# A change to a kernel

A Trainium2 kernel in Tile for eight cores. Each change is traced through the code before it is run; then its result is given, and at the end why.

## The inputs

From the reference program:

~~~python
kernel_name = 'mk_adaln_d1_jaxref_r4_b4c9d0'
~~~

The reference program's inputs, by name, type and shape, before any split over the cores:

~~~text
L0_attn_x: bfloat16 [1, 4096, 256]
L0_attn_Wq: bfloat16 [256, 256]
L0_attn_bq: bfloat16 [256]
L0_attn_Wk: bfloat16 [256, 256]
L0_attn_bk: bfloat16 [256]
L0_attn_Wv: bfloat16 [256, 256]
L0_attn_bv: bfloat16 [256]
L0_attn_Wo: bfloat16 [256, 256]
L0_attn_bo: bfloat16 [256]
L0_ffn_gate_w: bfloat16 [256, 8]
L0_ffn_gate_b: bfloat16 [8]
L0_ffn_W1: bfloat16 [8, 256, 1024]
L0_ffn_b1: bfloat16 [8, 1024]
L0_ffn_W2: bfloat16 [8, 1024, 256]
L0_ffn_b2: bfloat16 [8, 256]
L0_c: bfloat16 [1, 256]
L0_wmod: bfloat16 [256, 1536]
~~~

## The kernel

This version passes the check below.

~~~python
import concourse.bass as bass
import concourse.tile as tile
from concourse import mybir
from concourse.kernels.custom_comms.mesh import (
    tile_mesh_allgather_device,
    tile_mesh_alltoall_device,
)
from concourse.masks import make_identity
F32 = mybir.dt.float32
BF = mybir.dt.bfloat16
OP = mybir.AluOpType
AF = mybir.ActivationFunctionType
GROUPS = [list(range(8))]
ALL = ("core_a", "core_b", "hbm")
S, D, HD = 4096, 256, 16
NB = 8
E, FF = 8, 1024
SHIFT = 0.25
def input_shard_spec():
    return {
        "L0_attn_Wq": (None, ALL),
        "L0_attn_Wk": (None, ALL),
        "L0_attn_Wv": (None, ALL),
        "L0_attn_bq": (ALL,),
        "L0_attn_bk": (ALL,),
    }
def kernel(tc: tile.TileContext, ins: dict, outs: list) -> None:
    nc = tc.nc
    x = ins["L0_attn_x"]
    out = outs[0]
    pid = nc.sync.partition_id()
    from contextlib import ExitStack
    with ExitStack() as es:
        cst = es.enter_context(tc.sbuf_pool(name="cst", bufs=1))
        wrk = es.enter_context(tc.sbuf_pool(name="wrk", bufs=2))
        ppool = es.enter_context(tc.sbuf_pool(name="ppool", bufs=4))
        post = es.enter_context(tc.sbuf_pool(name="post", bufs=2))
        ps_s = es.enter_context(tc.psum_pool(name="ps_s", bufs=2))
        ps_o = es.enter_context(tc.psum_pool(name="ps_o", bufs=1))
        ps_m = es.enter_context(tc.psum_pool(name="ps_m", bufs=2))
        ps_y = es.enter_context(tc.psum_pool(name="ps_y", bufs=1))
        xt = []
        for b in range(NB):
            t = cst.tile([128, 4, D], BF, name=f"xt{b}")
            nc.sync.dma_start(out=t[:], in_=x[0, b * 512:(b + 1) * 512, :].rearrange("(t p) d -> p t d", p=128))
            xt.append(t)
            if b == 0:
                c_col = cst.tile([128, 2], BF, name="c_col")
                nc.scalar.dma_start(out=c_col[:], in_=ins["L0_c"][0, :].rearrange("(k p) -> p k", p=128))
                wmod = cst.tile([128, 2, 1536], BF, name="wmod")
                nc.scalar.dma_start(out=wmod[:], in_=ins["L0_wmod"].rearrange("(k p) n -> p k n", p=128))
                wqkv = cst.tile([128, 3, 2, 32], BF, name="wqkv")
                for i, n in enumerate(("Wq", "Wk", "Wv")):
                    nc.gpsimd.dma_start(out=wqkv[:, i], in_=ins["L0_attn_" + n].rearrange("(k p) n -> p k n", p=128))
                bq_col = cst.tile([128, 1], BF, name="bq_col")
                bk_col = cst.tile([128, 1], BF, name="bk_col")
                for t_, n in ((bq_col, "bq"), (bk_col, "bk")):
                    for g in range(4):
                        for s in range(2):
                            h = g % 2
                            nc.gpsimd.dma_start(
                                out=t_[32 * g + 16 * s:32 * g + 16 * s + 16, :],
                                in_=ins["L0_attn_" + n][16 * h:16 * h + 16].rearrange("(p o) -> p o", o=1))
        wo = cst.tile([128, 2, D], BF, name="wo")
        nc.scalar.dma_start(out=wo[:], in_=ins["L0_attn_Wo"].rearrange("(k p) n -> p k n", p=128))
        bv_col = cst.tile([128, 2], BF, name="bv_col")
        nc.scalar.dma_start(out=bv_col[:], in_=ins["L0_attn_bv"].rearrange("(k p) -> p k", p=128))
        bo_bc = cst.tile([128, D], BF, name="bo_bc")
        nc.scalar.dma_start(out=bo_bc[:], in_=ins["L0_attn_bo"].rearrange("(o n) -> o n", o=1).to_broadcast([128, D]))
        gw = cst.tile([128, 2, E], BF, name="gw")
        nc.scalar.dma_start(out=gw[:], in_=ins["L0_ffn_gate_w"].rearrange("(k p) n -> p k n", p=128))
        gb_bc = cst.tile([128, E], BF, name="gb_bc")
        nc.scalar.dma_start(out=gb_bc[:], in_=ins["L0_ffn_gate_b"].rearrange("(o n) -> o n", o=1).to_broadcast([128, E]))
        b1r = cst.tile([64, 128], BF, name="b1r")
        nc.scalar.dma_start(out=b1r[:], in_=ins["L0_ffn_b1"].rearrange("e (f p) -> (e f) p", p=128))
        b2 = cst.tile([E, D], BF, name="b2")
        nc.scalar.dma_start(out=b2[:], in_=ins["L0_ffn_b2"][:, :])
        xown = cst.tile([128, 4, D], BF, name="xown")
        for j in range(4):
            nc.sync.dma_start(out=xown[:, j], in_=x[0, bass.ds(pid * 128 + j * 1024, 128), :])
        w1, w2 = [], []
        for e in range(E):
            a = cst.tile([128, 2, FF], BF, name=f"w1_{e}")
            nc.sync.dma_start(out=a[:], in_=ins["L0_ffn_W1"][e].rearrange("(k p) n -> p k n", p=128))
            w1.append(a)
            a = cst.tile([128, 8, D], BF, name=f"w2_{e}")
            nc.sync.dma_start(out=a[:], in_=ins["L0_ffn_W2"][e].rearrange("(f p) n -> p f n", p=128))
            w2.append(a)
        ident = cst.tile([128, 128], BF, name="ident")
        make_identity(nc, ident[:])
        zeros = cst.tile([128, 512], BF, name="zeros")
        nc.vector.memset(zeros[:], 0.0)
        mhalf = cst.tile([128, 4], F32, name="mhalf")
        nc.gpsimd.memset(mhalf[:], -0.5)
        rid = cst.tile([128, 1], mybir.dt.int32, name="rid")
        nc.gpsimd.iota(rid[:], pattern=[[0, 1]], base=0, channel_multiplier=1)
        rb = cst.tile([128, 1], mybir.dt.int32, name="rb")
        nc.vector.tensor_scalar(rb[:], rid[:], 16, None, OP.bitwise_and)
        notind = cst.tile([128, 1], F32, name="notind")
        nc.vector.tensor_scalar(notind[:], rb[:], 1.0 / 16.0, None, OP.mult)
        ind = cst.tile([128, 1], F32, name="ind")
        nc.vector.tensor_scalar(ind[:], notind[:], -1.0, 1.0, OP.mult, OP.add)
        bq = cst.tile([128, 1], F32, name="bq")
        nc.vector.tensor_copy(bq[:], bq_col[:])
        tb = cst.tile([128, 1], F32, name="tb")
        nc.vector.scalar_tensor_tensor(tb[:], bq[:], notind[:], ind[:], OP.mult, OP.add)
        kb = cst.tile([128, 1], F32, name="kb")
        nc.vector.tensor_tensor(kb[:], bk_col[:], ind[:], OP.mult)
        kb2 = cst.tile([128, 1], F32, name="kb2")
        nc.vector.scalar_tensor_tensor(kb2[:], notind[:], -SHIFT, kb[:], OP.mult, OP.add)
        wqd = cst.tile([128, 2, 4, 2, 16], BF, name="wqd")
        wkd = cst.tile([128, 2, 4, 2, 16], BF, name="wkd")
        nc.vector.memset(wkd[:], 0.0)
        for k in range(2):
            for g in range(2):
                sq = wqkv[:, 0, k, :].rearrange("p (h i) -> p h i", h=2)
                sk = wqkv[:, 1, k, :].rearrange("p (h i) -> p h i", h=2)
                for s in range(2):
                    nc.gpsimd.tensor_copy(wqd[:, k, 2 * g:2 * g + 2, s, :], sq)
                nc.gpsimd.tensor_copy(wkd[:, k, 2 * g:2 * g + 2, 0, :], sk)
        vaug = cst.tile([128, 32, 2, 17], BF, name="vaug")
        nc.gpsimd.memset(vaug[:, :, :, 16:17], 1.0)
        th = cst.tile([128, 2], F32, name="th")
        nc.scalar.activation(th[:], c_col[:], AF.Tanh, scale=0.5)
        sg = cst.tile([128, 2], F32, name="sg")
        nc.vector.tensor_scalar(sg[:], th[:], 0.5, 0.5, OP.mult, OP.add)
        sc_c = cst.tile([128, 2], BF, name="sc_c")
        nc.vector.tensor_tensor(sc_c[:], sg[:], c_col[:], OP.mult)
        sc_b = cst.tile([128, 2, 128], BF, name="sc_b")
        nc.vector.tensor_copy(sc_b[:], sc_c[:].unsqueeze(2).to_broadcast([128, 2, 128]))
        mps = ps_m.tile([128, 512], F32, name="mm", tag="mm")
        for vi, v in enumerate((0, 1, 3, 4)):
            for ch in range(2):
                col = 2 * vi + ch
                for k in range(2):
                    nc.tensor.matmul(mps[:, col:col + 1], wmod[:, k, 256 * v + 128 * ch:256 * v + 128 * ch + 128],
                                     sc_c[:, k:k + 1], start=(k == 0), stop=(k == 1))
        mcol = cst.tile([128, 4, 2], F32, name="mcol")
        nc.vector.tensor_copy(mcol[:].rearrange("p a b -> p (a b)"), mps[:, 0:8])
        for vi in (1, 3):
            nc.vector.tensor_scalar(mcol[:, vi], mcol[:, vi], 1.0, None, OP.add)
        sa, ca, sb, cb = (mcol[:, i] for i in range(4))
        gates = []
        def post_setup():
            for gi, v in enumerate((2, 5)):
                gps = ps_m.tile([128, 512], F32, name="mm", tag="mm")
                for k in range(2):
                    nc.tensor.matmul(gps[:, 0:D], sc_b[:, k, :], wmod[:, k, 256 * v:256 * v + 256],
                                     start=(k == 0), stop=(k == 1))
                graw = cst.tile([128, D], F32, name=f"graw{gi}")
                nc.vector.tensor_copy(graw[:], gps[:, 0:D])
                sgn = cst.tile([128, D], F32, name=f"sgn{gi}")
                nc.vector.tensor_scalar(sgn[:], graw[:], 0.0, 2.0, OP.is_ge, OP.mult)
                nc.vector.tensor_scalar(sgn[:], sgn[:], -1.0, None, OP.add)
                nc.vector.tensor_tensor(graw[:], graw[:], sgn[:], OP.mult)
                g_ = cst.tile([128, D], F32, name=f"g{gi}")
                nc.vector.scalar_tensor_tensor(g_[:], graw[:], 0.25, sgn[:], OP.max, OP.mult)
                gates.append(g_)
            ga = gates[0]
            bvb = cst.tile([128, 2, 128], BF, name="bvb")
            nc.vector.tensor_copy(bvb[:], bv_col[:].unsqueeze(2).to_broadcast([128, 2, 128]))
            bps = ps_m.tile([128, 512], F32, name="mm", tag="mm")
            for k in range(2):
                nc.tensor.matmul(bps[:, 0:D], bvb[:, k, :], wo[:, k, :], start=(k == 0), stop=(k == 1))
            boe = cst.tile([128, D], F32, name="boe")
            nc.vector.tensor_tensor(boe[:], bps[:, 0:D], bo_bc[:], OP.add)
            nc.vector.tensor_tensor(boe[:], boe[:], ga[:], OP.mult)
            wog = cst.tile([128, 2, D], BF, name="wog")
            for k in range(2):
                nc.vector.tensor_tensor(wog[:, k], wo[:, k], ga[:], OP.mult)
            xr = cst.tile([128, 4, D], F32, name="xr")
            for j in range(4):
                nc.gpsimd.tensor_tensor(xr[:, j], xown[:, j], boe[:], OP.add)
            b1ps = ps_m.tile([128, 64], BF, name="mm", tag="mm")
            nc.tensor.transpose(b1ps[:], b1r[:], ident[0:64, 0:64])
            b1c = cst.tile([128, 64], F32, name="b1c")
            nc.vector.tensor_copy(b1c[:], b1ps[:])
            return wog, xr, b1c
        hT = cst.tile([128, 2, S], BF, name="hT")
        QT, KT = [], []
        def qkv(b):
            mv = wrk.tile([128, 4, 2], F32, name="mv")
            for t in range(4):
                st = wrk.tile([128, 6], F32, name="st", bufs=4)
                nc.vector.bn_stats(st[:], xt[b][:, t, :])
                nc.vector.bn_aggr(mv[:, t, :], st[:])
            ve = wrk.tile([128, 4], F32, name="ve")
            nc.gpsimd.tensor_scalar(ve[:], mv[:, :, 1], 1.0, 1e-5, OP.mult, OP.add)
            rs = wrk.tile([128, 4], F32, name="rs")
            nc.gpsimd.tensor_tensor(rs[:], ve[:], mhalf[:], OP.pow)
            tp = ps_m.tile([128, 2, 4, 128], BF, name="tp", tag="mm")
            for t in range(4):
                hh = wrk.tile([128, D], BF, name="hh", bufs=4)
                nc.vector.tensor_scalar(hh[:], xt[b][:, t, :], mv[:, t, 0:1], rs[:, t:t + 1], OP.subtract, OP.mult)
                for k in range(2):
                    nc.tensor.transpose(tp[:, k, t, :], hh[:, 128 * k:128 * k + 128], ident[:])
            sl = slice(512 * b, 512 * b + 512)
            for k in range(2):
                nc.vector.tensor_scalar(hT[:, k, sl], tp[:, k].rearrange("p a b -> p (a b)"),
                                        ca[:, k:k + 1], sa[:, k:k + 1], OP.mult, OP.add)
            qp = ps_m.tile([128, 512], F32, name="mm", tag="mm")
            for k in range(2):
                nc.tensor.matmul(qp[:], wqd[:, k].rearrange("p a b c -> p (a b c)"), hT[:, k, sl], start=(k == 0), stop=(k == 1))
            qt_ = wrk.tile([128, 512], F32, name="qt_")
            nc.vector.tensor_scalar(qt_[:], qp[:], notind[:], tb[:], OP.mult, OP.add)
            q_ = cst.tile([128, 512], BF, name=f"QT{b}")
            nc.vector.scalar_tensor_tensor(q_[:], qp[:], bq[:], qt_[:], OP.add, OP.mult)
            QT.append(q_)
            kp = ps_m.tile([128, 512], F32, name="mm", tag="mm")
            for k in range(2):
                nc.tensor.matmul(kp[:], wkd[:, k].rearrange("p a b c -> p (a b c)"), hT[:, k, sl], start=(k == 0), stop=(k == 1))
            k_ = cst.tile([128, 512], BF, name=f"KT{b}")
            nc.vector.tensor_scalar(k_[:], kp[:], kb2[:], None, OP.add)
            KT.append(k_)
            vp = ps_m.tile([128, 4, 32], F32, name="vp", tag="mm")
            for t in range(4):
                for k in range(2):
                    nc.tensor.matmul(vp[:, t, :], hT[:, k, 512 * b + 128 * t:512 * b + 128 * t + 128], wqkv[:, 2, k, :],
                                     start=(k == 0), stop=(k == 1))
            nc.vector.tensor_copy(vaug[:, 4 * b:4 * b + 4, :, 0:16], vp[:].rearrange("p t (h i) -> p t h i", h=2))
        den = cst.tile([128, NB, 8], F32, name="den")
        def attention(b, send):
            o = ps_o.tile([128, 4, 2, 17], F32, name="o")
            nc.tensor.matmul(o[:].rearrange("p a b c -> p (a b c)"), zeros[:, 0:128], zeros[:, 0:136],
                             start=True, stop=False, skip_group_check=True)
            def kslice(g, j):
                return KT[j // 4][32 * g:32 * g + 32, 128 * (j % 4):128 * (j % 4) + 128]
            def run(width, segs):
                sp = ps_s.tile([128, 2, 512], F32, name="sp")
                for h in range(2):
                    for si, (c0, j, q0, nq, _) in enumerate(segs):
                        g = h + 2 * (segs[0][1] % 2)
                        nc.tensor.matmul(sp[:, h, c0:c0 + 128 * nq], kslice(g, j),
                                         QT[b][32 * g:32 * g + 32, 128 * q0:128 * (q0 + nq)],
                                         start=True, stop=True)
                p = ppool.tile([128, 2, 512], BF, name="p")
                nc.scalar.activation(p[:, :, 0:width], sp[:, :, 0:width], AF.Exp, scale=0.25)
                for (c0, j, q0, nq, masked) in segs:
                    if masked:
                        nc.gpsimd.affine_select(p[:, :, c0:c0 + 128], p[:, :, c0:c0 + 128],
                                                pattern=[[0, 2], [1, 128]], compare_op=OP.is_ge,
                                                fill=0.0, base=0, channel_multiplier=-1)
                for (c0, j, q0, nq, _) in segs:
                    for t in range(nq):
                        for h in range(2):
                            nc.tensor.matmul(o[:, q0 + t, h, :], p[:, h, c0 + 128 * t:c0 + 128 * t + 128],
                                             vaug[:, j, h, :], start=False, stop=False, skip_group_check=True)
            for j in range(4 * b + 2):
                run(512, [(0, j, 0, 4, j == 4 * b + 1)])
            if b < 7:
                run(512, [(0, 4 * b + 2, 1, 3, True), (384, 4 * b + 4, 3, 1, True)])
            else:
                run(384, [(0, 4 * b + 2, 1, 3, True)])
            run(256, [(0, 4 * b + 3, 2, 2, True)])
            ov = o[:].rearrange("p a b c -> p (a b) c")
            nc.vector.tensor_copy(den[:, b, :], ov[:, :, 16])
            rden = wrk.tile([128, 8], F32, name="rden")
            nc.vector.reciprocal(rden[:], den[:, b, :])
            nc.vector.tensor_tensor(
                send.rearrange("p t (h i) -> p (t h) i", h=2), ov[:, :, 0:16],
                rden[:].unsqueeze(2).to_broadcast([128, 8, 16]), OP.mult)
        def ln_stats(src, tag):
            st = post.tile([128, 6], F32, name="pst")
            nc.vector.bn_stats(st[:], src)
            mv = post.tile([128, 2], F32, name="pmv")
            nc.vector.bn_aggr(mv[:], st[:])
            ve = post.tile([128, 1], F32, name="pve")
            nc.gpsimd.tensor_scalar(ve[:], mv[:, 1:2], 1.0, 1e-5, OP.mult, OP.add)
            rs = post.tile([128, 1], F32, name="prs")
            nc.gpsimd.tensor_tensor(rs[:], ve[:], mhalf[:, 0:1], OP.pow)
            return mv, rs
        x2s, h2s, combs, b2ts = {}, {}, {}, {}
        def after(j, send):
            rec = post.tile([128, 8, 32], BF, name=f"rec{j}", bufs=1)
            tile_mesh_alltoall_device(tc, rec[:], send[:], replica_groups=GROUPS, stream="a2a")
            tp = ps_m.tile([128, 2, 128], BF, name="tp2", tag="mm")
            rv = rec[:].rearrange("p r f -> p (r f)")
            for k in range(2):
                nc.tensor.transpose(tp[:, k, :], rv[:, 128 * k:128 * k + 128], ident[:])
            aT = post.tile([128, 2, 128], BF, name="aT")
            nc.vector.tensor_copy(aT[:], tp[:])
            wp = ps_m.tile([128, 512], F32, name="mm", tag="mm")
            for k in range(2):
                nc.tensor.matmul(wp[:, 0:D], aT[:, k, :], wog[:, k, :], start=(k == 0), stop=(k == 1))
            x2 = post.tile([128, D], F32, name=f"x2_{j}", bufs=1)
            nc.vector.tensor_tensor(x2[:], wp[:, 0:D], xr[:, j], OP.add)
            mv, rs = ln_stats(x2[:], "p")
            h2 = post.tile([128, D], BF, name="h2")
            nc.vector.tensor_scalar(h2[:], x2[:], mv[:, 0:1], rs[:], OP.subtract, OP.mult)
            tp = ps_m.tile([128, 2, 128], BF, name="tp2", tag="mm")
            for k in range(2):
                nc.tensor.transpose(tp[:, k, :], h2[:, 128 * k:128 * k + 128], ident[:])
            h2T = post.tile([128, 2, 128], BF, name=f"h2T{j}", bufs=1)
            for k in range(2):
                nc.vector.tensor_scalar(h2T[:, k, :], tp[:, k, :], cb[:, k:k + 1], sb[:, k:k + 1], OP.mult, OP.add)
            gp = ps_m.tile([128, 512], F32, name="mm", tag="mm")
            for k in range(2):
                nc.tensor.matmul(gp[:, 0:E], h2T[:, k, :], gw[:, k, :], start=(k == 0), stop=(k == 1))
            gs = post.tile([128, E], F32, name="gs")
            nc.vector.tensor_tensor(gs[:], gp[:, 0:E], gb_bc[:], OP.add)
            m8 = post.tile([128, 8], F32, name="m8")
            i8 = post.tile([128, 8], mybir.dt.uint32, name="i8")
            nc.vector.max(m8[:], gs[:])
            nc.vector.max_index(i8[:], m8[:], gs[:])
            i8f = post.tile([128, 2], F32, name="i8f")
            nc.vector.tensor_copy(i8f[:], i8[:, 0:2])
            dm = post.tile([128, 1], F32, name="dm")
            nc.vector.tensor_tensor(dm[:], m8[:, 1:2], m8[:, 0:1], OP.subtract)
            ex = post.tile([128, 1], F32, name="ex")
            nc.scalar.activation(ex[:], dm[:], AF.Exp)
            pr = post.tile([128, 2], F32, name="pr")
            nc.vector.tensor_scalar(pr[:, 1:2], ex[:], 1.0, None, OP.add)
            nc.vector.reciprocal(pr[:, 0:1], pr[:, 1:2])
            nc.vector.tensor_tensor(pr[:, 1:2], ex[:], pr[:, 0:1], OP.mult)
            comb = post.tile([128, E], F32, name=f"comb{j}", bufs=1)
            c2 = post.tile([128, E], F32, name="c2")
            nc.vector.tensor_scalar(c2[:], iota8[:], i8f[:, 1:2], pr[:, 1:2], OP.is_equal, OP.mult)
            nc.vector.tensor_scalar(comb[:], iota8[:], i8f[:, 0:1], pr[:, 0:1], OP.is_equal, OP.mult)
            nc.vector.tensor_tensor(comb[:], comb[:], c2[:], OP.add)
            cbf = post.tile([128, E], BF, name="cbf")
            nc.vector.tensor_copy(cbf[:], comb[:])
            cp = ps_m.tile([128, 128], BF, name="cp", tag="mm")
            nc.tensor.transpose(cp[0:E, :], cbf[:], ident[:])
            cT = post.tile([E, 128], BF, name="cT")
            nc.vector.tensor_copy(cT[:], cp[0:E, :])
            bp = ps_m.tile([128, 512], F32, name="mm", tag="mm")
            nc.tensor.matmul(bp[:, 0:D], cT[:], b2[:], start=True, stop=True)
            b2t = post.tile([128, D], F32, name=f"b2t{j}", bufs=1)
            nc.vector.tensor_copy(b2t[:], bp[:, 0:D])
            x2s[j], h2s[j], combs[j], b2ts[j] = x2, h2T, comb, b2t
        def moe(j):
            acc = b2ts[j]
            for e in range(E):
                y = ps_y.tile([128, D], F32, name="y")
                hs = []
                for half in range(2):
                    hp = ps_m.tile([128, 4, 128], F32, name="hp", tag="mm")
                    for f in range(4):
                        ff = 4 * half + f
                        for k in range(2):
                            nc.tensor.matmul(hp[:, f, :], w1[e][:, k, 128 * ff:128 * ff + 128], h2s[j][:, k, :],
                                             start=(k == 0), stop=(k == 1))
                    hb = post.tile([128, 4, 128], BF, name="hb", bufs=4)
                    for f in range(4):
                        ff = 4 * half + f
                        nc.vector.tensor_scalar(hb[:, f, :], hp[:, f, :], b1c[:, 8 * e + ff:8 * e + ff + 1], 0.0, OP.add, OP.max)
                    for f in range(4):
                        ff = 4 * half + f
                        nc.tensor.matmul(y[:], hb[:, f, :], w2[e][:, ff, :], start=(ff == 0), stop=(ff == 7))
                nacc = post.tile([128, D], F32, name="acc", bufs=3)
                nc.vector.scalar_tensor_tensor(nacc[:], y[:], combs[j][:, e:e + 1], acc[:], OP.mult, OP.add)
                acc = nacc
            t_ = post.tile([128, D], F32, name="fin")
            nc.gpsimd.tensor_tensor(t_[:], acc[:], gates[1][:], OP.mult)
            x3 = post.tile([128, D], BF, name=f"x3_{j}", bufs=1)
            nc.gpsimd.tensor_tensor(x3[:], t_[:], x2s[j][:], OP.add)
            ev = post.tile([128, 8, D], BF, name=f"ev{j}", bufs=1)
            tile_mesh_allgather_device(tc, ev[:], x3[:], "R p f -> S p R f", replica_groups=GROUPS, stream="out")
            nc.sync.dma_start(out=out[0, 1024 * j:1024 * j + 1024, :].rearrange("(r p) d -> p r d", p=128), in_=ev[:])
        iota8i = cst.tile([128, E], mybir.dt.int32, name="iota8i")
        nc.gpsimd.iota(iota8i[:], pattern=[[1, E]], base=0, channel_multiplier=0)
        iota8 = cst.tile([128, E], F32, name="iota8")
        nc.vector.tensor_copy(iota8[:], iota8i[:])
        qkv(0)
        send = None
        for b in range(NB):
            if b + 1 < NB:
                qkv(b + 1)
            if b == 0:
                wog, xr, b1c = post_setup()
            if b % 2 == 0:
                send = post.tile([128, 8, 32], BF, name=f"send{b // 2}", bufs=1)
            attention(b, send[:, 4 * (b % 2):4 * (b % 2) + 4, :])
            if b % 2 == 1:
                after(b // 2, send)
        for j in range(4):
            moe(j)
~~~

## The check

Each version is built for the chip and then run in the instruction-level simulator with its race detector on. The run must end, and the outputs must be finite and agree with the reference within bounds. A version can fail by a data race, a semaphore race, a deadlock, NaN or inf, wrong values, a read of memory that it has not written, or a refusal by the build. The simulator fills memory that was never written with NaN and refuses most reads of bytes that still belong to an earlier tile. Tile gives a tile its slot at its first write; tiles of one tag take their slots in the order in which the code first writes them, while other ready work may be reordered; a deadlock over slots is found when the kernel is built.

## Change 1, to the kernel above

~~~diff
--- before.py
+++ after.py
@@ -15,6 +15,7 @@
 S, D, HD = 4096, 256, 16
 NB = 8
 E, FF = 8, 1024
+BLK = [(0, 128), (1024, 128), (2048, 128), (3072, 64), (3584, 64)]
 SHIFT = 0.25
 def input_shard_spec():
     return {
@@ -33,12 +34,11 @@
     with ExitStack() as es:
         cst = es.enter_context(tc.sbuf_pool(name="cst", bufs=1))
         wrk = es.enter_context(tc.sbuf_pool(name="wrk", bufs=2))
-        ppool = es.enter_context(tc.sbuf_pool(name="ppool", bufs=4))
+        ppool = es.enter_context(tc.sbuf_pool(name="ppool", bufs=6))
         post = es.enter_context(tc.sbuf_pool(name="post", bufs=2))
-        ps_s = es.enter_context(tc.psum_pool(name="ps_s", bufs=2))
-        ps_o = es.enter_context(tc.psum_pool(name="ps_o", bufs=1))
-        ps_m = es.enter_context(tc.psum_pool(name="ps_m", bufs=2))
-        ps_y = es.enter_context(tc.psum_pool(name="ps_y", bufs=1))
+        ps_s = es.enter_context(tc.psum_pool(name="ps_s", bufs=3))
+        ps_x = es.enter_context(tc.psum_pool(name="ps_x", bufs=1))
+        ps_m = es.enter_context(tc.psum_pool(name="ps_m", bufs=1))
         xt = []
         for b in range(NB):
             t = cst.tile([128, 4, D], BF, name=f"xt{b}")
@@ -75,9 +75,10 @@
         nc.scalar.dma_start(out=b1r[:], in_=ins["L0_ffn_b1"].rearrange("e (f p) -> (e f) p", p=128))
         b2 = cst.tile([E, D], BF, name="b2")
         nc.scalar.dma_start(out=b2[:], in_=ins["L0_ffn_b2"][:, :])
-        xown = cst.tile([128, 4, D], BF, name="xown")
-        for j in range(4):
-            nc.sync.dma_start(out=xown[:, j], in_=x[0, bass.ds(pid * 128 + j * 1024, 128), :])
+        xown = cst.tile([128, 5, D], BF, name="xown")
+        nc.vector.memset(xown[64:128, 3:5, :], 0.0)
+        for j, (q0, T) in enumerate(BLK):
+            nc.sync.dma_start(out=xown[0:T, j], in_=x[0, bass.ds(pid * T + q0, T), :])
         w1, w2 = [], []
         for e in range(E):
             a = cst.tile([128, 2, FF], BF, name=f"w1_{e}")
@@ -168,17 +169,19 @@
             wog = cst.tile([128, 2, D], BF, name="wog")
             for k in range(2):
                 nc.vector.tensor_tensor(wog[:, k], wo[:, k], ga[:], OP.mult)
-            xr = cst.tile([128, 4, D], F32, name="xr")
-            for j in range(4):
+            xr = cst.tile([128, 5, D], F32, name="xr")
+            for j in range(5):
                 nc.gpsimd.tensor_tensor(xr[:, j], xown[:, j], boe[:], OP.add)
             b1ps = ps_m.tile([128, 64], BF, name="mm", tag="mm")
             nc.tensor.transpose(b1ps[:], b1r[:], ident[0:64, 0:64])
-            b1c = cst.tile([128, 64], F32, name="b1c")
-            nc.vector.tensor_copy(b1c[:], b1ps[:])
-            return wog, xr, b1c
-        hT = cst.tile([128, 2, S], BF, name="hT")
-        QT, KT = [], []
-        def qkv(b):
+            nb1 = cst.tile([128, 64], BF, name="nb1")
+            nc.vector.tensor_scalar(nb1[:], b1ps[:], -1.0, None, OP.mult)
+            return wog, xr, nb1
+        X = ps_x.tile([128, 512], F32, name="X")
+        XO = X[:, 0:136].rearrange("p (a c) -> p a c", c=17)
+        nc.tensor.matmul(X[:], zeros[:, 0:128], zeros[:], start=True, stop=False, skip_group_check=True)
+        QT, KT = {}, {}
+        def g_qkv(b):
             mv = wrk.tile([128, 4, 2], F32, name="mv")
             for t in range(4):
                 st = wrk.tile([128, 6], F32, name="st", bufs=4)
@@ -188,111 +191,145 @@
             nc.gpsimd.tensor_scalar(ve[:], mv[:, :, 1], 1.0, 1e-5, OP.mult, OP.add)
             rs = wrk.tile([128, 4], F32, name="rs")
             nc.gpsimd.tensor_tensor(rs[:], ve[:], mhalf[:], OP.pow)
+            hh = []
+            for t in range(4):
+                h_ = wrk.tile([128, D], BF, name="hh", bufs=8)
+                nc.vector.tensor_scalar(h_[:], xt[b][:, t, :], mv[:, t, 0:1], rs[:, t:t + 1], OP.subtract, OP.mult)
+                hh.append(h_)
+            yield
             tp = ps_m.tile([128, 2, 4, 128], BF, name="tp", tag="mm")
             for t in range(4):
-                hh = wrk.tile([128, D], BF, name="hh", bufs=4)
-                nc.vector.tensor_scalar(hh[:], xt[b][:, t, :], mv[:, t, 0:1], rs[:, t:t + 1], OP.subtract, OP.mult)
                 for k in range(2):
-                    nc.tensor.transpose(tp[:, k, t, :], hh[:, 128 * k:128 * k + 128], ident[:])
-            sl = slice(512 * b, 512 * b + 512)
+                    nc.tensor.transpose(tp[:, k, t, :], hh[t][:, 128 * k:128 * k + 128], ident[:])
+            hT = wrk.tile([128, 2, 512], BF, name="hT")
+            sl = slice(0, 512)
             for k in range(2):
                 nc.vector.tensor_scalar(hT[:, k, sl], tp[:, k].rearrange("p a b -> p (a b)"),
                                         ca[:, k:k + 1], sa[:, k:k + 1], OP.mult, OP.add)
-            qp = ps_m.tile([128, 512], F32, name="mm", tag="mm")
-            for k in range(2):
-                nc.tensor.matmul(qp[:], wqd[:, k].rearrange("p a b c -> p (a b c)"), hT[:, k, sl], start=(k == 0), stop=(k == 1))
+            yield
+            qk = ps_s.tile([128, 2, 512], F32, name="sp")
+            for k in range(2):
+                nc.tensor.matmul(qk[:, 0], wqd[:, k].rearrange("p a b c -> p (a b c)"), hT[:, k, sl], start=(k == 0), stop=(k == 1))
+            for k in range(2):
+                nc.tensor.matmul(qk[:, 1], wkd[:, k].rearrange("p a b c -> p (a b c)"), hT[:, k, sl], start=(k == 0), stop=(k == 1))
             qt_ = wrk.tile([128, 512], F32, name="qt_")
-            nc.vector.tensor_scalar(qt_[:], qp[:], notind[:], tb[:], OP.mult, OP.add)
+            nc.vector.tensor_scalar(qt_[:], qk[:, 0], notind[:], tb[:], OP.mult, OP.add)
             q_ = cst.tile([128, 512], BF, name=f"QT{b}")
-            nc.vector.scalar_tensor_tensor(q_[:], qp[:], bq[:], qt_[:], OP.add, OP.mult)
-            QT.append(q_)
-            kp = ps_m.tile([128, 512], F32, name="mm", tag="mm")
-            for k in range(2):
-                nc.tensor.matmul(kp[:], wkd[:, k].rearrange("p a b c -> p (a b c)"), hT[:, k, sl], start=(k == 0), stop=(k == 1))
+            nc.vector.scalar_tensor_tensor(q_[:], qk[:, 0], bq[:], qt_[:], OP.add, OP.mult)
+            QT[b] = q_
             k_ = cst.tile([128, 512], BF, name=f"KT{b}")
-            nc.vector.tensor_scalar(k_[:], kp[:], kb2[:], None, OP.add)
-            KT.append(k_)
+            nc.vector.tensor_scalar(k_[:], qk[:, 1], kb2[:], None, OP.add)
+            KT[b] = k_
             vp = ps_m.tile([128, 4, 32], F32, name="vp", tag="mm")
             for t in range(4):
                 for k in range(2):
-                    nc.tensor.matmul(vp[:, t, :], hT[:, k, 512 * b + 128 * t:512 * b + 128 * t + 128], wqkv[:, 2, k, :],
+                    nc.tensor.matmul(vp[:, t, :], hT[:, k, 128 * t:128 * t + 128], wqkv[:, 2, k, :],
                                      start=(k == 0), stop=(k == 1))
             nc.vector.tensor_copy(vaug[:, 4 * b:4 * b + 4, :, 0:16], vp[:].rearrange("p t (h i) -> p t h i", h=2))
+            yield
         den = cst.tile([128, NB, 8], F32, name="den")
-        def attention(b, send):
-            o = ps_o.tile([128, 4, 2, 17], F32, name="o")
-            nc.tensor.matmul(o[:].rearrange("p a b c -> p (a b c)"), zeros[:, 0:128], zeros[:, 0:136],
-                             start=True, stop=False, skip_group_check=True)
-            def kslice(g, j):
-                return KT[j // 4][32 * g:32 * g + 32, 128 * (j % 4):128 * (j % 4) + 128]
-            def run(width, segs):
-                sp = ps_s.tile([128, 2, 512], F32, name="sp")
+        def kslice(g, j):
+            return KT[j // 4][32 * g:32 * g + 32, 128 * (j % 4):128 * (j % 4) + 128]
+        def groups(b):
+            gs = [(512, [(0, j, 0, 4, j == 4 * b + 1)]) for j in range(4 * b + 2)]
+            if b < NB - 1:
+                gs.append((512, [(0, 4 * b + 2, 1, 3, True), (384, 4 * b + 4, 3, 1, True)]))
+            else:
+                gs.append((384, [(0, 4 * b + 2, 1, 3, True)]))
+            gs.append((256, [(0, 4 * b + 3, 2, 2, True)]))
+            return gs
+        def scores(b, grp, par):
+            width, segs = grp
+            sp = ps_s.tile([128, 2, 512], F32, name="sp")
+            for (c0, j, q0, nq, _) in segs:
                 for h in range(2):
-                    for si, (c0, j, q0, nq, _) in enumerate(segs):
-                        g = h + 2 * (segs[0][1] % 2)
-                        nc.tensor.matmul(sp[:, h, c0:c0 + 128 * nq], kslice(g, j),
-                                         QT[b][32 * g:32 * g + 32, 128 * q0:128 * (q0 + nq)],
-                                         start=True, stop=True)
-                p = ppool.tile([128, 2, 512], BF, name="p")
-                nc.scalar.activation(p[:, :, 0:width], sp[:, :, 0:width], AF.Exp, scale=0.25)
-                for (c0, j, q0, nq, masked) in segs:
-                    if masked:
-                        nc.gpsimd.affine_select(p[:, :, c0:c0 + 128], p[:, :, c0:c0 + 128],
-                                                pattern=[[0, 2], [1, 128]], compare_op=OP.is_ge,
-                                                fill=0.0, base=0, channel_multiplier=-1)
-                for (c0, j, q0, nq, _) in segs:
-                    for t in range(nq):
-                        for h in range(2):
-                            nc.tensor.matmul(o[:, q0 + t, h, :], p[:, h, c0 + 128 * t:c0 + 128 * t + 128],
-                                             vaug[:, j, h, :], start=False, stop=False, skip_group_check=True)
-            for j in range(4 * b + 2):
-                run(512, [(0, j, 0, 4, j == 4 * b + 1)])
-            if b < 7:
-                run(512, [(0, 4 * b + 2, 1, 3, True), (384, 4 * b + 4, 3, 1, True)])
-            else:
-                run(384, [(0, 4 * b + 2, 1, 3, True)])
-            run(256, [(0, 4 * b + 3, 2, 2, True)])
-            ov = o[:].rearrange("p a b c -> p (a b) c")
-            nc.vector.tensor_copy(den[:, b, :], ov[:, :, 16])
+                    g = h + 2 * par
+                    nc.tensor.matmul(sp[:, h, c0:c0 + 128 * nq], kslice(g, j),
+                                     QT[b][32 * g:32 * g + 32, 128 * q0:128 * (q0 + nq)], start=True, stop=True)
+            return sp
+        def expo(grp, sp):
+            width, segs = grp
+            p = ppool.tile([128, 2, 512], BF, name="p")
+            nc.scalar.activation(p[:, :, 0:width], sp[:, :, 0:width], AF.Exp, scale=0.25)
+            for (c0, j, q0, nq, masked) in segs:
+                if masked:
+                    nc.gpsimd.affine_select(p[:, :, c0:c0 + 128], p[:, :, c0:c0 + 128],
+                                            pattern=[[0, 2], [1, 128]], compare_op=OP.is_ge,
+                                            fill=0.0, base=0, channel_multiplier=-1)
+            return p
+        def pv(grp, p):
+            for (c0, j, q0, nq, _) in grp[1]:
+                for t in range(nq):
+                    for h in range(2):
+                        nc.tensor.matmul(XO[:, 2 * (q0 + t) + h, :], p[:, h, c0 + 128 * t:c0 + 128 * t + 128],
+                                         vaug[:, j, h, :], start=False, stop=False, skip_group_check=True)
+        def finish(b):
+            oraw = wrk.tile([128, 8, 17], F32, name="oraw")
+            nc.vector.tensor_copy(oraw[:], XO)
+            if b < NB - 1:
+                nc.vector.memset(X[:, 0:136], 0.0)
+            nc.vector.tensor_copy(den[:, b, :], oraw[:, :, 16])
             rden = wrk.tile([128, 8], F32, name="rden")
             nc.vector.reciprocal(rden[:], den[:, b, :])
-            nc.vector.tensor_tensor(
-                send.rearrange("p t (h i) -> p (t h) i", h=2), ov[:, :, 0:16],
-                rden[:].unsqueeze(2).to_broadcast([128, 8, 16]), OP.mult)
-        def ln_stats(src, tag):
+            j = b // 2 if b < 6 else b - 3
+            T = BLK[j][1]
+            if T == 128:
+                if b % 2 == 0:
+                    sends[j] = post.tile([128, 8, 32], BF, name=f"send{j}", bufs=1)
+                nc.vector.tensor_tensor(
+                    sends[j][:, 4 * (b % 2):4 * (b % 2) + 4, :].rearrange("p t (h i) -> p (t h) i", h=2), oraw[:, :, 0:16],
+                    rden[:].unsqueeze(2).to_broadcast([128, 8, 16]), OP.mult)
+            else:
+                sends[j] = post.tile([64, 8, 32], BF, name=f"send{j}", bufs=1)
+                for u in range(2):
+                    pr = slice(64 * u, 64 * u + 64)
+                    for h in range(2):
+                        nc.vector.tensor_tensor(
+                            sends[j][:].rearrange("p (t u) (h i) -> p t u h i", u=2, h=2)[:, :, u, h, :],
+                            oraw[pr].rearrange("p (t h) i -> p t h i", h=2)[:, :, h, 0:16],
+                            rden[pr].rearrange("p (t h) -> p t h", h=2)[:, :, h].unsqueeze(2).to_broadcast([64, 4, 16]), OP.mult)
+            if T == 64 or b % 2 == 1:
+                rec = post.tile([128, 8, 32], BF, name=f"rec{j}", bufs=1)
+                if T == 64:
+                    nc.gpsimd.memset(rec[64:128], 0.0)
+                tile_mesh_alltoall_device(tc, rec[0:T], sends[j][:], replica_groups=GROUPS, stream="a2a")
+                recs[j] = rec
+        sends, recs = {}, {}
+        st_ = {}
+        def g_after(j):
+            T = BLK[j][1]
+            rec = recs[j]
+            tp = ps_m.tile([128, 2, 128], BF, name="tp2", tag="mm")
+            rv = rec[:].rearrange("p r f -> p (r f)")
+            for k in range(2):
+                nc.tensor.transpose(tp[:, k, :], rv[:, 128 * k:128 * k + 128], ident[:])
+            aT = post.tile([128, 2, 128], BF, name="aT")
+            nc.vector.tensor_copy(aT[:], tp[:])
+            yield
+            wp = ps_m.tile([128, 512], F32, name="mm", tag="mm")
+            for k in range(2):
+                nc.tensor.matmul(wp[:, 0:D], aT[:, k, :], wog[:, k, :], start=(k == 0), stop=(k == 1))
+            x2 = post.tile([128, D], F32, name=f"x2_{j}", bufs=1)
+            nc.vector.tensor_tensor(x2[:], wp[:, 0:D], xr[:, j], OP.add)
             st = post.tile([128, 6], F32, name="pst")
-            nc.vector.bn_stats(st[:], src)
+            nc.vector.bn_stats(st[:], x2[:])
             mv = post.tile([128, 2], F32, name="pmv")
             nc.vector.bn_aggr(mv[:], st[:])
             ve = post.tile([128, 1], F32, name="pve")
             nc.gpsimd.tensor_scalar(ve[:], mv[:, 1:2], 1.0, 1e-5, OP.mult, OP.add)
             rs = post.tile([128, 1], F32, name="prs")
             nc.gpsimd.tensor_tensor(rs[:], ve[:], mhalf[:, 0:1], OP.pow)
-            return mv, rs
-        x2s, h2s, combs, b2ts = {}, {}, {}, {}
-        def after(j, send):
-            rec = post.tile([128, 8, 32], BF, name=f"rec{j}", bufs=1)
-            tile_mesh_alltoall_device(tc, rec[:], send[:], replica_groups=GROUPS, stream="a2a")
-            tp = ps_m.tile([128, 2, 128], BF, name="tp2", tag="mm")
-            rv = rec[:].rearrange("p r f -> p (r f)")
-            for k in range(2):
-                nc.tensor.transpose(tp[:, k, :], rv[:, 128 * k:128 * k + 128], ident[:])
-            aT = post.tile([128, 2, 128], BF, name="aT")
-            nc.vector.tensor_copy(aT[:], tp[:])
-            wp = ps_m.tile([128, 512], F32, name="mm", tag="mm")
-            for k in range(2):
-                nc.tensor.matmul(wp[:, 0:D], aT[:, k, :], wog[:, k, :], start=(k == 0), stop=(k == 1))
-            x2 = post.tile([128, D], F32, name=f"x2_{j}", bufs=1)
-            nc.vector.tensor_tensor(x2[:], wp[:, 0:D], xr[:, j], OP.add)
-            mv, rs = ln_stats(x2[:], "p")
             h2 = post.tile([128, D], BF, name="h2")
             nc.vector.tensor_scalar(h2[:], x2[:], mv[:, 0:1], rs[:], OP.subtract, OP.mult)
+            yield
+            yield
             tp = ps_m.tile([128, 2, 128], BF, name="tp2", tag="mm")
             for k in range(2):
                 nc.tensor.transpose(tp[:, k, :], h2[:, 128 * k:128 * k + 128], ident[:])
             h2T = post.tile([128, 2, 128], BF, name=f"h2T{j}", bufs=1)
             for k in range(2):
                 nc.vector.tensor_scalar(h2T[:, k, :], tp[:, k, :], cb[:, k:k + 1], sb[:, k:k + 1], OP.mult, OP.add)
+            yield
             gp = ps_m.tile([128, 512], F32, name="mm", tag="mm")
             for k in range(2):
                 nc.tensor.matmul(gp[:, 0:E], h2T[:, k, :], gw[:, k, :], start=(k == 0), stop=(k == 1))
@@ -312,66 +349,175 @@
             nc.vector.tensor_scalar(pr[:, 1:2], ex[:], 1.0, None, OP.add)
             nc.vector.reciprocal(pr[:, 0:1], pr[:, 1:2])
             nc.vector.tensor_tensor(pr[:, 1:2], ex[:], pr[:, 0:1], OP.mult)
-            comb = post.tile([128, E], F32, name=f"comb{j}", bufs=1)
+            cc = post.tile([128, E], F32, name="cc")
             c2 = post.tile([128, E], F32, name="c2")
             nc.vector.tensor_scalar(c2[:], iota8[:], i8f[:, 1:2], pr[:, 1:2], OP.is_equal, OP.mult)
-            nc.vector.tensor_scalar(comb[:], iota8[:], i8f[:, 0:1], pr[:, 0:1], OP.is_equal, OP.mult)
-            nc.vector.tensor_tensor(comb[:], comb[:], c2[:], OP.add)
-            cbf = post.tile([128, E], BF, name="cbf")
-            nc.vector.tensor_copy(cbf[:], comb[:])
-            cp = ps_m.tile([128, 128], BF, name="cp", tag="mm")
-            nc.tensor.transpose(cp[0:E, :], cbf[:], ident[:])
-            cT = post.tile([E, 128], BF, name="cT")
-            nc.vector.tensor_copy(cT[:], cp[0:E, :])
-            bp = ps_m.tile([128, 512], F32, name="mm", tag="mm")
-            nc.tensor.matmul(bp[:, 0:D], cT[:], b2[:], start=True, stop=True)
-            b2t = post.tile([128, D], F32, name=f"b2t{j}", bufs=1)
-            nc.vector.tensor_copy(b2t[:], bp[:, 0:D])
-            x2s[j], h2s[j], combs[j], b2ts[j] = x2, h2T, comb, b2t
-        def moe(j):
-            acc = b2ts[j]
+            nc.vector.tensor_scalar(cc[:], iota8[:], i8f[:, 0:1], pr[:, 0:1], OP.is_equal, OP.mult)
+            comb = post.tile([128, E], BF, name="comb")
+            nc.vector.tensor_tensor(comb[:], cc[:], c2[:], OP.add)
+            st_[j] = (x2, h2T)
+            yield
+            yield
+            combB = post.tile([128, E, T], BF, name=f"combB{j}", bufs=1)
+            ne = 512 // 128
+            for e0 in range(0, E, ne):
+                cps = ps_m.tile([128, ne, 128], F32, name="mm", tag="mm")
+                for e in range(e0, e0 + ne):
+                    nc.tensor.matmul(cps[:, e - e0, :], comb[:, e:e + 1].to_broadcast([128, 128]), ident[:], start=True, stop=True)
+                nc.vector.tensor_copy(combB[:, e0:e0 + ne, :], cps[:, :, 0:T])
+                yield
+            cps = ps_m.tile([128, 128], BF, name="cp", tag="mm")
+            nc.tensor.transpose(cps[0:E, :], comb[:], ident[:])
+            nc.vector.tensor_copy(cT[0:E, :], cps[0:E, :])
+            st_[j] = (x2, h2T, combB)
+            yield
+        cT = cst.tile([128, 128], BF, name="cT")
+        nc.gpsimd.memset(cT[:], 0.0)
+        b2p = cst.tile([128, D], BF, name="b2p")
+        nc.gpsimd.memset(b2p[:], 0.0)
+        def g_b2p():
+            bp = X[:, 144:160].rearrange("p (d e) -> p d e", e=E)
             for e in range(E):
-                y = ps_y.tile([128, D], F32, name="y")
-                hs = []
-                for half in range(2):
-                    hp = ps_m.tile([128, 4, 128], F32, name="hp", tag="mm")
-                    for f in range(4):
-                        ff = 4 * half + f
+                for d in range(2):
+                    for f in range(8):
+                        nc.tensor.matmul(bp[:, d, e:e + 1], w2[e][:, f, 128 * d:128 * d + 128], nb1[:, 8 * e + f:8 * e + f + 1],
+                                         start=False, stop=False, skip_group_check=True)
+                if e % 2 == 1 and e < E - 1:
+                    yield
+            bT = post.tile([128, 2, E], BF, name="bT", bufs=1)
+            nc.vector.tensor_scalar(bT[:], bp, -1.0, None, OP.mult)
+            yield
+            bq_ = ps_m.tile([128, D], BF, name="cp", tag="mm")
+            for d in range(2):
+                nc.tensor.transpose(bq_[0:E, 128 * d:128 * d + 128], bT[:, d, :], ident[:])
+            nc.vector.tensor_tensor(b2p[0:E, :], bq_[0:E, :], b2[:], OP.add)
+            yield
+        def g_moe(j):
+            T = BLK[j][1]
+            x2, h2T, combB = st_[j]
+            Y = X[:, 256:512] if T == 128 else X[:, 256:384]
+            nc.vector.memset(Y, 0.0)
+            nf = 512 // T
+            pend = []
+            def down(e, f0, hs):
+                for f in range(nf):
+                    ff = f0 + f
+                    if T == 128:
+                        nc.tensor.matmul(Y, hs[:, f, :], w2[e][:, ff, :], start=False, stop=False, skip_group_check=True)
+                    else:
+                        for d in range(2):
+                            nc.tensor.matmul(Y[:, T * d:T * d + T], w2[e][:, ff, 128 * d:128 * d + 128], hs[:, f, :],
+                                             start=False, stop=False, skip_group_check=True)
+            if T == 128:
+                nc.tensor.matmul(Y, cT[:], b2p[:], start=False, stop=False, skip_group_check=True)
+            else:
+                for d in range(2):
+                    nc.tensor.matmul(Y[:, T * d:T * d + T], b2p[:, 128 * d:128 * d + 128], cT[:, 0:T],
+                                     start=False, stop=False, skip_group_check=True)
+            for e in range(E):
+                for f0 in range(0, 8, nf):
+                    hp = ps_m.tile([128, nf, T], F32, name="hp", tag="mm")
+                    for f in range(nf):
                         for k in range(2):
-                            nc.tensor.matmul(hp[:, f, :], w1[e][:, k, 128 * ff:128 * ff + 128], h2s[j][:, k, :],
+                            nc.tensor.matmul(hp[:, f, :], w1[e][:, k, 128 * (f0 + f):128 * (f0 + f) + 128], h2T[:, k, 0:T],
                                              start=(k == 0), stop=(k == 1))
-                    hb = post.tile([128, 4, 128], BF, name="hb", bufs=4)
-                    for f in range(4):
-                        ff = 4 * half + f
-                        nc.vector.tensor_scalar(hb[:, f, :], hp[:, f, :], b1c[:, 8 * e + ff:8 * e + ff + 1], 0.0, OP.add, OP.max)
-                    for f in range(4):
-                        ff = 4 * half + f
-                        nc.tensor.matmul(y[:], hb[:, f, :], w2[e][:, ff, :], start=(ff == 0), stop=(ff == 7))
-                nacc = post.tile([128, D], F32, name="acc", bufs=3)
-                nc.vector.scalar_tensor_tensor(nacc[:], y[:], combs[j][:, e:e + 1], acc[:], OP.mult, OP.add)
-                acc = nacc
-            t_ = post.tile([128, D], F32, name="fin")
-            nc.gpsimd.tensor_tensor(t_[:], acc[:], gates[1][:], OP.mult)
-            x3 = post.tile([128, D], BF, name=f"x3_{j}", bufs=1)
-            nc.gpsimd.tensor_tensor(x3[:], t_[:], x2s[j][:], OP.add)
-            ev = post.tile([128, 8, D], BF, name=f"ev{j}", bufs=1)
+                    hm = post.tile([128, nf, T], BF, name="hm", tag="hm", bufs=3)
+                    nc.vector.tensor_tensor(hm[:], hp[:], nb1[:, 8 * e + f0:8 * e + f0 + nf].unsqueeze(2).to_broadcast([128, nf, T]), OP.max)
+                    hs = post.tile([128, nf, T], BF, name="hs", tag="hs", bufs=5)
+                    nc.gpsimd.tensor_tensor(hs[:], hm[:], combB[:, e:e + 1, :].to_broadcast([128, nf, T]), OP.mult)
+                    pend.append((e, f0, hs))
+                    if len(pend) > 2:
+                        down(*pend.pop(0))
+                    yield
+            while pend:
+                down(*pend.pop(0))
+                yield
+            x3 = post.tile([T, D], BF, name=f"x3_{j}", bufs=1)
+            t_ = post.tile([T, D], F32, name="fin")
+            if T == 128:
+                nc.vector.tensor_tensor(t_[:], Y, gates[1][:], OP.mult)
+            else:
+                yT = post.tile([128, 2, T], BF, name="yT")
+                nc.vector.tensor_copy(yT[:], Y.rearrange("p (d t) -> p d t", d=2))
+                yp = ps_m.tile([T, D], BF, name="cp", tag="mm")
+                for d in range(2):
+                    nc.tensor.transpose(yp[:, 128 * d:128 * d + 128], yT[:, d, :], ident[:])
+                nc.vector.tensor_tensor(t_[:], yp[:], gates[1][0:T], OP.mult)
+            nc.vector.tensor_tensor(x3[:], t_[:], x2[0:T], OP.add)
+            ev = post.tile([T, 8, D], BF, name=f"ev{j}", tag="ev", bufs=2)
             tile_mesh_allgather_device(tc, ev[:], x3[:], "R p f -> S p R f", replica_groups=GROUPS, stream="out")
-            nc.sync.dma_start(out=out[0, 1024 * j:1024 * j + 1024, :].rearrange("(r p) d -> p r d", p=128), in_=ev[:])
+            q0 = BLK[j][0]
+            nc.sync.dma_start(out=out[0, q0:q0 + 8 * T, :].rearrange("(r p) d -> p r d", p=T), in_=ev[:])
+            yield
         iota8i = cst.tile([128, E], mybir.dt.int32, name="iota8i")
         nc.gpsimd.iota(iota8i[:], pattern=[[1, E]], base=0, channel_multiplier=0)
         iota8 = cst.tile([128, E], F32, name="iota8")
         nc.vector.tensor_copy(iota8[:], iota8i[:])
-        qkv(0)
-        send = None
-        for b in range(NB):
-            if b + 1 < NB:
-                qkv(b + 1)
-            if b == 0:
-                wog, xr, b1c = post_setup()
-            if b % 2 == 0:
-                send = post.tile([128, 8, 32], BF, name=f"send{b // 2}", bufs=1)
-            attention(b, send[:, 4 * (b % 2):4 * (b % 2) + 4, :])
-            if b % 2 == 1:
-                after(b // 2, send)
-        for j in range(4):
-            moe(j)
+        with tc.manual_schedule(engines={mybir.EngineType.PE}):
+            for _ in g_qkv(0):
+                pass
+            for _ in g_qkv(1):
+                pass
+            wog, xr, nb1 = post_setup()
+            qq = []
+            chains = []
+            ffn = []
+            def chain(j):
+                yield from g_after(j)
+                ffn.append(g_moe(j))
+            def step(lst):
+                while lst:
+                    try:
+                        next(lst[0])
+                        return True
+                    except StopIteration:
+                        lst.pop(0)
+                return False
+            cyc = 0
+            prev = None
+            waiting = []
+            for b in range(NB):
+                if 0 < b < NB - 1:
+                    qq.append(g_qkv(b + 1))
+                gs = groups(b)
+                for ci in range(0, len(gs), 2):
+                    ga, gb = gs[ci], gs[ci + 1]
+                    sa_ = scores(b, ga, 0)
+                    sb_ = scores(b, gb, 1)
+                    pa = expo(ga, sa_)
+                    pb = expo(gb, sb_)
+                    if prev:
+                        pv(prev[1], prev[2])
+                    step(qq)
+                    for w in list(waiting):
+                        if cyc >= w[0]:
+                            chains.append(w[1])
+                            waiting.remove(w)
+                    did = step(chains)
+                    step(ffn)
+                    if prev:
+                        pv(prev[3], prev[4])
+                        if prev[0] != b:
+                            finish(prev[0])
+                            pb_ = prev[0]
+                            if pb_ in (1, 3, 5, 6):
+                                waiting.append((cyc + 3, chain(pb_ // 2 if pb_ < 6 else pb_ - 3)))
+                    prev = (b, ga, pa, gb, pb)
+                    cyc += 1
+                    if b == 2 and ci == 0:
+                        qq.append(g_b2p())
+                while step(qq):
+                    pass
+            pv(prev[1], prev[2])
+            pv(prev[3], prev[4])
+            finish(NB - 1)
+            while step(chains):
+                step(ffn)
+            for _ in range(4):
+                step(ffn)
+            chains.append(chain(4))
+            while step(chains):
+                if len(ffn) == 1:
+                    step(ffn)
+            while step(ffn):
+                pass
~~~

### Trace

1. Hunks in order. `BLK` splits the sequence into three blocks of 8x128 rows and two of 8x64. Pools: `ppool` 6, `ps_s` 3, `ps_x` 1, `ps_m` 1; `ps_o`, `ps_y` gone. `xown`, `xr` grow to 5 columns, with a memset of `xown[64:128, 3:5]`. `b1c` becomes the negated BF `nb1`. One bank `X` holds attention sums (columns 0:136), bias sums (144:160) and `Y` (256:512). `qkv`, `after`, `moe` become generators; `hT` becomes a 512-column `wrk` tile; `qk` takes an `sp` slot; attention splits into `scores`, `expo`, `pv`, `finish`. `combB`, a shared `cT` and a padded `b2p` appear; `ev` gets one tag with two slots. The driver interleaves all under `manual_schedule` for PE.

2. Do the banks fit? `sp` is 4096 bytes, so 3 x 2 = 6; `X` is 2048 bytes, one; the largest `mm` tile, `tp` [128,2,4,128] BF, is 2048 bytes, one. Eight in all.

3. Does SBUF fit? Growth: `ppool` +4096, `combB` +8192, `hs`+`hm` 8192 against `hb`+`acc` 7168, `hh` +2048, `oraw` +1088, some further small tiles. Removed: the 16384-byte `hT` (two 2048-byte slots replace it), 8192 of `ev`, 4096 of `b2t`. The total does not grow materially.

4. Do the start=False sums on `X` begin at zero with their bits set? `nc.tensor.matmul(X[:], zeros[:, 0:128], zeros[:], start=True` writes all 512 columns of all partitions, and no later start=True goes to that bank. The PSUM page of the Trainium skill states that VectorE writes leave the bits alone, so `nc.vector.memset(X[:, 0:136], 0.0)` followed by start=False adds onto zero. Columns 144:160 are used once, after the initial zero. `Y` is memset at the head of each `g_moe`. No region overlaps another.

5. Does VectorE meet PE in bank `X`? Both go through one tile, and same-bank pairs of two engines within a tensor are ordered by the framework. All `X` matmuls use 128 rows, so row tiles do not mix there. In `scores`, `g = h + 2 * par` gives bank h of one tile a single row group; par 0 and par 1 use different tiles.

6. Are K, Q and V emitted before use? b=0 has 4 groups, and blocks 0 and 1 are computed up front. At b=1, `g_qkv(2)` enters `qq`; steps at ci=0, 2, 4 reach its third yield, past `KT[b] = k_` and the `vaug` copy. The group naming `4*b+4` = 8 is index 6, scored at ci=6. Just in time. Larger b have more cycles: b=2 finishes `g_qkv(3)` at its third of 6. The last needed, `g_qkv(7)`, is queued at b=6. b=7 omits the next-block segment. The group count 4b+4 is even, so `gs[ci + 1]` exists.

7. Is `finish` placed right? In b's first cycle both halves of b-1's last pair go through `pv`, then `finish(prev[0])` copies `XO` and clears it; b's own `pv` starts one cycle later.

8. Can the shared `cT` be overwritten before its reader? Cycles per b are 2b+2, so starts are 0, 2, 6, 12, 20, 30, 42, 56 and the end is 72. Chains enter at 9, 23, 45, 59. `g_after` yields nine times, writing `cT` in the ninth step: 17, 31, 53, 67. `g_moe` is appended one cycle later: 18, 32, 54, 68. A 128-row `g_moe` yields 16+2+1 = 19 times. So moe(0) runs 18..36, moe(1) starts at 37 (before the write at 53), moe(2) starts at 56 (after 53, before 67) and has taken 16 steps by 71. Four further steps give 17, 18, 19, and the fourth exhausts it and starts moe(3), which reads `cT`. Only then is `chain(4)` appended, whose ninth step rewrites `cT`. Each reader gets its own block.

9. Is `b2p` ready by cycle 18? `g_b2p` joins at cycle 6, gets steps 9, 10, 11, and the drain at b=2's end finishes it. moe(0) follows.

10. Is the bias algebra right? relu(h+b1) = max(h, -b1) + b1; `hm` takes the maximum with `nb1`. `bp` sums W2 times -b1, `bT` negates, and `b2p` adds b2. `cT` rows above E and `b2p` rows above E are memset to zero, so the 128-row contraction is finite. The `combB` matmul with the broadcast column and identity places comb[n,e] on every partition.

11. The 64-row blocks: `r = 2t+u` owns rows 128t+64u, and `"p (t u) (h i) -> p t u h i"` writes just that. Both VectorE inputs start at partition 64 for u=1, the same quadrant; only the output starts at 0, which does not hang it. `rec[64:128]` is memset and `xown[64:128, 3:5]` is memset, so the transpose and `xr` read written bytes. `Y` [128, 2x64] is transposed with `w2` as stationary, then `yT` through `ident` gives [64,256] BF, matching dtype. The output rows q0..q0+512 use p=64.

12. Can a slot wait close a cycle, PE being in order? Every `mm` tile is written and read within one generator step, so no other generator's tile comes between. `qk` is consumed in its step too. `pend` holds at most three `hs` of five slots: push i waits on down(i-5), which PE issued earlier. `p` keeps two pairs alive of three. `hh` holds eight, freed by transposes that precede the third block's writes. No cycle found.

13. Operand legality: GpSimd gets `hm`, `combB`, `hs`, `rec`, all SBUF. PSUM is read by VectorE with at most one PSUM input (`hp` with `nb1`, `Y` with `gates`). VectorE's PSUM memsets are F32. Names: `nb1`, `wog`, `xr` are bound before the generators read them; `sa_`, `sb_` leave `sa`, `sb` intact.

14. Does sharing `ev` break remote writes? moe(2)'s `ev` reuses moe(0)'s slot, which peers write. The slot is given locally after the output DMA's read; whether peers wait on that lies inside `tile_mesh_allgather_device`, which is not printed. Likewise the interleaving of "a2a" with "out". Nothing printed shows a fault.

15. Precision: `comb`, `hm`, `hs`, `yT` round to BF, comparable to the existing `hb` and `x3`. Routing still comes from F32 `gs`.

16. Weighing: no certain fault appears. The riskiest printed access is the single `cT`, closed by `for _ in range(4)` followed by `chains.append(chain(4))`. The remaining risk is the reused `ev` slot under remote writes. The forecast is a pass.

Verdict before the run: it passes the check (chance of passing: 77 in 100).

### Result

The version passed the check.

## Why change 1 passed

A near version deadlocked:

~~~text
concourse.bass_interp.DeadlockException: Deadlock detected!
Tile hh_2003 (needed by I-2004, InstTensorScalarPtr from kernel.py::197) is waiting for a slot of tag 'hh' (without tag= or offset=, a tile's tag is its name) of pool 'wrk' (bufs=8); all of that tag's slots are held by hh_1090, hh_1092, hh_1094, hh_1096, hh_1441, hh_1443, hh_1445, hh_1447.
Tile tp2_867 (needed by I-868, InstMatmult from kernel.py::305) is waiting for a slot of tag 'mm' of pool 'ps_m' (bufs=1); all of that tag's slots are held by mm_834.
If the tiles on a line above must be live at the same time, raise bufs= for their tag or give some of them another tag.
[cut]
~~~

From that version to this one:

~~~diff
--- before.py
+++ after.py
@@ -377,14 +377,14 @@
         nc.gpsimd.memset(b2p[:], 0.0)
         def g_b2p():
-            bp = ps_m.tile([128, 2, E], F32, name="mm", tag="mm")
+            bp = X[:, 144:160].rearrange("p (d e) -> p d e", e=E)
             for e in range(E):
                 for d in range(2):
                     for f in range(8):
                         nc.tensor.matmul(bp[:, d, e:e + 1], w2[e][:, f, 128 * d:128 * d + 128], nb1[:, 8 * e + f:8 * e + f + 1],
-                                         start=(f == 0), stop=(f == 7))
+                                         start=False, stop=False, skip_group_check=True)
                 if e % 2 == 1 and e < E - 1:
                     yield
             bT = post.tile([128, 2, E], BF, name="bT", bufs=1)
-            nc.vector.tensor_scalar(bT[:], bp[:], -1.0, None, OP.mult)
+            nc.vector.tensor_scalar(bT[:], bp, -1.0, None, OP.mult)
             yield
             bq_ = ps_m.tile([128, D], BF, name="cp", tag="mm")
~~~

The riskiest place is the single `mm` slot of `ps_m` (`bufs=1`), which every generator shares while PE runs under `manual_schedule` in written order. A tile held across a `yield` would block any other generator's `mm` tile that PE meets in between. The deciding rule comes from the code and the message: a slot frees only after its tile's last access, a write or a read. Here every `mm` tile is written and read within one step, and `bp = X[:, 144:160]` keeps the bias sum, which spans yields, out of that pool.

In the near version, `bp` was an `mm` tile. At cycle 9 the first `g_b2p` step issues e=0 and 1, which is 2 x 2 x 8 = 32 matmuls, then yields. In the same cycle `chain(0)` enters and its `tp2` transpose comes next on PE. The message fits: `tp2_867` waits on `mm_834`, and the gap of ids holds exactly those 32 instructions, so `mm_834` is `bp`, the `mm` tile written just before `tp2` and the only one that the repair moves. Its release needs `bT`, which needs matmuls queued behind `tp2`. The full `hh` slots are likely downstream of stuck PE.

In `X`, the initial zero matmul with `start=True` sets the bits of all 512 columns, and no later matmul there uses `start=True`. Accumulating with `start=False` therefore adds onto zero, by the skill page's PSUM rule. The build found the deadlock, so no program reached a chip.

The trace in hindsight. Step 12 decided it, with "Every `mm` tile is written and read within one generator step"; step 4 covers the sums that live in `X` instead, and step 9 has `g_b2p` stepping at cycles 9, 10 and 11, beside the chain that enters at 9. Recounted: cycle starts, nine yields of `g_after`, 19 of a 128-row `g_moe`, four closing steps, eight banks. Step 16 ranked the shared `cT` first; the near version broke at the `mm` slot instead. Step 14 rested on left-out collective code. The simulator pass closes its doubt about the reused `ev` slot for the check, but not for a chip (not run). Steps 3 and 15 left the space sum and precision partly open; the pass settles both for the check.

To carry over. When generators are interleaved on an engine whose order is fixed, check each tile of a single-slot tag: if its last read needs work that this engine issues only after the generator's next yield, no other step in between may first write another tile of that tag on that engine.
